# A change to a kernel

A Trainium2 kernel in Tile for eight cores. Each change is traced through the code before it is run; then its result is given, and at the end why.

## The inputs

From the reference program:

~~~python
kernel_name = 'mk_macaron_d1_jaxref_r8_f5131b'
~~~

The reference program's inputs, by name, type and shape, before any split over the cores:

~~~text
L0_attn_hidden_states: bfloat16 [4, 512, 256]
L0_attn_w_qkv: bfloat16 [768, 256]
L0_attn_w_o: bfloat16 [256, 256]
L0_ffn_Wg: bfloat16 [256, 8]
L0_ffn_w1: bfloat16 [8, 256, 1024]
L0_ffn_w2: bfloat16 [8, 1024, 256]
~~~

## The kernel

This version passes the check below.

~~~python
import ml_dtypes
import numpy as np
import concourse.bass as bass
import concourse.tile as tile
from concourse import mybir
from concourse.libnrt import (
    CoreAddress,
    get_dma_mask_from_physical,
    logical_to_physical_core_id,
)
F32 = mybir.dt.float32
BF = mybir.dt.bfloat16
ALU = mybir.AluOpType
AF = mybir.ActivationFunctionType
AX = mybir.AxisListType
E = 8
NS = 88
HOT = 2
TS = 7 * NS
PIECES = [(q, min(128, TS - q)) for q in range(0, TS, 128)] + [(TS, NS)]
CAP = 640.0
NEG = -30000.0
def input_shard_spec():
    return {"L0_attn_hidden_states": (("core_a", "core_b"), None, None)}
def _tables():
    p = np.arange(128)
    us = (p[:, None] < p[None, :]).astype(np.float32)
    tri = np.where(p[None, :] <= p[:, None], 0.0, NEG)
    j = np.arange(NS)[None, :]
    bf = np.concatenate(
        [
            np.eye(128),
            1024.0 * np.eye(128) - us,
            tri,
            j - p[:, None],
            j - p[:, None] - 128,
            -np.ones((128, 128)),
            np.ones((128, 128)),
        ],
        axis=1,
    )
    core = np.zeros((8, 128, 44), np.float32)
    for c in range(8):
        b, h = c // 2, c % 2
        own = [4 * b + h, 4 * b + 3 - h]
        glob = [4 * (r // 2) + (r % 2 if t == 0 else 3 - r % 2) for r in range(8) for t in range(2)]
        for t in range(2):
            core[c, :, t * 16 : (t + 1) * 16] = [
                float(g < own[t] and not (t == 1 and g == own[0])) for g in glob
            ]
        core[c, :, 32] = h
        core[c, :, 33] = 1 - h
        core[c, :, 34] = 0.0 if h else NEG
        core[c, :, 35] = NEG if h else 0.0
        core[c, :, 36] = -((p % 32) == 16).astype(np.float32)
        core[c, :, 37] = p
        core[c, :, 38] = p + 128
        core[c, :, 39] = 1e-5
    return bf.astype(ml_dtypes.bfloat16), core
def _route(arm, rank):
    dst = logical_to_physical_core_id(arm.logical - arm.logical % 8 + rank, arm.node_id_4)
    a = CoreAddress.from_physical(dst)
    return dict(pid=a.pnc, routing_id=a.rid, dma_engine_mask=get_dma_mask_from_physical(arm.pa.phys, dst))
def kernel(tc: tile.TileContext, ins: dict, outs: list) -> None:
    nc = tc.nc
    x_d = ins["L0_attn_hidden_states"]
    wqkv_d = ins["L0_attn_w_qkv"]
    wo_d = ins["L0_attn_w_o"]
    wg_d = ins["L0_ffn_Wg"]
    w1_d = ins["L0_ffn_w1"]
    w2_d = ins["L0_ffn_w2"]
    out = outs[0]
    tb_np, core_np = _tables()
    tb_d = nc.inline_tensor(tb_np, name="tb")
    core_d = nc.inline_tensor(core_np, name="coretab")
    V, S, P, G = nc.vector, nc.scalar, nc.tensor, nc.gpsimd
    from contextlib import ExitStack
    with ExitStack() as st:
        const = st.enter_context(tc.sbuf_pool(name="const", bufs=1))
        wk = st.enter_context(tc.sbuf_pool(name="wk", bufs=2))
        ps = st.enter_context(tc.psum_pool(name="ps", bufs=1))
        turns = {}
        def bank(ring, shape, dt):
            k = turns[ring] = turns.get(ring, -1) + 1
            return ps.tile(shape, dt, tag=f"A{ring[k % len(ring)]}", bufs=1, name="pA")
        def pA(shape, dt=F32):
            return bank((0, 1, 2, 3, 4, 5), shape, dt)
        pA6 = pA
        def pM(shape, dt=F32):
            return bank((0, 1, 2), shape, dt)
        def pX(shape, dt=F32):
            return bank((3, 4, 5), shape, dt)
        def pC(shape, dt=F32):
            return ps.tile(shape, dt, tag="C", bufs=2, name="pC")
        fin = const.tile([128, 8, 2, 256], BF, name="fin")
        cntR = [const.tile([1, 8, 16], F32, name=f"cntR{i}") for i in range(2)]
        recvT = const.tile([128, 2, 256], BF, name="recvT")
        wB = [const.tile([128, 2048], BF, name=f"wB{e}") for e in range(E)]
        cc = st.enter_context(
            tc.collective(
                replica_groups=[list(range(8))],
                shared_outs=[fin[:], cntR[0][:], cntR[1][:], recvT[:]] + [w[:] for w in wB[2:]],
                sems=13,
            )
        )
        S.preload_act_table_set("natural_log_exp_and_others")
        pid = nc.sync.partition_id()
        h = pid % 2
        xt = const.tile([128, 2, 256], BF, name="xt")
        nc.sync.dma_start(xt[:, 0, :], x_d[0, bass.ds(h * 128, 128), :])
        nc.sync.dma_start(xt[:, 1, :], x_d[0, bass.ds(384 - h * 128, 128), :])
        tb = const.tile([128, tb_np.shape[1]], BF, name="tb")
        nc.scalar.dma_start(tb[:], tb_d[:, :])
        wg = const.tile([128, 2, E], BF, name="wg")
        nc.scalar.dma_start(wg[:], wg_d[:, :].rearrange("(c p) e -> p c e", p=128))
        ct = const.tile([128, 44], F32, name="ct")
        wA = [const.tile([128, 2048], BF, name=f"wA{e}") for e in range(E)]
        w1 = [[w[e][:, 0:1024].rearrange("p (c f) -> p c f", c=2) for w in (wA, wB)] for e in range(E)]
        w2 = [[w[e][:, 1024:2048].rearrange("p (k d) -> p k d", k=4) for w in (wA, wB)] for e in range(E)]
        wqkv = const.tile([128, 6, 256], BF, name="wqkv")
        wo = const.tile([128, 2, 256], BF, name="wo")
        loads = []
        def load(eng, e, own, hh):
            half = hh if own == 0 else 1 - hh
            loads.append(eng.dma_start(w1[e][own], w1_d[e, :, bass.ds(half * 512, 512)].rearrange("(c p) f -> p c f", p=128)))
            loads.append(eng.dma_start(w2[e][own], w2_d[e, bass.ds(half * 512, 512), :].rearrange("(k p) d -> p k d", p=128)))
        load(nc.sync, 0, 0, h)
        load(nc.sync, 0, 1, h)
        load(nc.sync, 1, 0, h)
        nc.sync.dma_start(ct[:], core_d[bass.ds(pid, 1), :, :].rearrange("o p f -> (o p) f"))
        load(nc.sync, 2, 0, h)
        load(nc.sync, 1, 1, h)
        for e in range(3, E):
            load(nc.sync, e, 0, h)
        for k in range(12, len(loads)):
            tc.add_manual_dep(
                loads[k].ins,
                loads[k - 3].ins.name,
                mybir.DependencyInfo(mybir.DependencyClass.Sync, mybir.DependencyReason.DATA),
                reason="leave the queues free for the sends",
            )
        def load_attention(after):
            for d in (
                nc.sync.dma_start(wqkv[:], wqkv_d[:, :].rearrange("(a p) f -> p a f", p=128)),
                nc.sync.dma_start(wo[:], wo_d[:, :].rearrange("(a p) f -> p a f", p=128)),
            ):
                tc.add_manual_dep(
                    d.ins,
                    after.ins.name,
                    mybir.DependencyInfo(mybir.DependencyClass.Sync, mybir.DependencyReason.DATA),
                    reason="behind the expert weights",
                )
        def send_weights(es):
            for arm in tc.SwitchCoreId([mybir.EngineType.Pool], n=128):
                rt = _route(arm, (arm.logical % 8) ^ 1)
                for e in es:
                    cc.remote_dma(wB[e][:], wA[e][:], remote_sem=cc.sems[5 + e], **rt)
                for e in es:
                    cc.wait_inc(cc.sems[5 + e], bin(rt["dma_engine_mask"]).count("1"), acquire=[wB[e][:]])
        ident = tb[:, 0:128]
        A0 = tb[:, 128:256]
        tri = tb[:, 256:384]
        iota = [tb[:, 384 + t * NS : 384 + (t + 1) * NS] for t in range(2)]
        o = 384 + 2 * NS
        nones = tb[:, o : o + 128]
        ones = tb[:, o + 128 : o + 256]
        eps = const.tile([128, 1], F32, name="eps")
        V.memset(eps[:], 1e-5)
        limit = const.tile([1, 1], F32, name="limit")
        V.memset(limit[:], 256.0 - NS)
        onesf = const.tile([1, 128], F32, name="onesf")
        V.memset(onesf[:], 1.0)
        ncs = const.tile([128, E], F32, name="ncs")
        pcs = pC([128, E])
        for c in range(2):
            P.matmul(pcs[:], lhsT=nones, rhs=wg[:, c, :], start=c == 0, stop=c == 1)
        V.tensor_copy(ncs[:], pcs[:])
        wqp = const.tile([128, 2, 4, 128], BF, name="wqp")
        wkp = const.tile([128, 2, 4, 128], BF, name="wkp")
        wvT = const.tile([128, 2, 256], BF, name="wvT")
        woT = const.tile([128, 2, 256], BF, name="woT")
        va = const.tile([128, 4, 16, 17], BF, name="va")
        Mp = const.tile([128, 4, 4, 4, 32], BF, name="Mp")
        rep = [const.tile([128, 2, 8], F32, name=f"rep{i}") for i in range(2)]
        V.memset(wqp[:], 0.0)
        for i in range(2):
            V.memset(rep[i][:], 3.0e38)
        V.memset(wkp[:], 0.0)
        V.memset(va[:, :, :, 16:17], 1.0)
        V.memset(Mp[:], 0.0)
        def order(first, then):
            tc.add_manual_dep(
                then.ins,
                first.ins.name,
                mybir.DependencyInfo(mybir.DependencyClass.NoSync, mybir.DependencyReason.DATA),
                reason="program order",
            )
        def warm(n, first=None):
            if n:
                pw = pA([128, 512])
                for _ in range(n):
                    m = P.matmul(pw[:], lhsT=wqp[:, 0, 0, :], rhs=wqp[:, 0, :, :], start=True, stop=True)
                    if first is not None:
                        order(first, m)
        def stats():
            mv = wk.tile([128, 2, 2], F32, name="mv")
            rs = wk.tile([128, 2], F32, name="rs")
            def one(t, src):
                stt = wk.tile([128, 6], F32, name="stt")
                V.bn_stats(stt[:], src)
                V.bn_aggr(mv[:, t, :], stt[:])
                S.activation(rs[:, t : t + 1], mv[:, t, 1:2], AF.Ln, bias=eps)
                S.activation(rs[:, t : t + 1], rs[:, t : t + 1], AF.Exp, scale=-0.5)
            return mv, rs, one
        def normalise(t, src, dst, mv, rs):
            return V.tensor_scalar(dst[:, t, :], src[:, t, :], mv[:, t, 0:1], rs[:, t : t + 1], ALU.subtract, ALU.mult)
        def transpose_tile(t, src, dst, copy):
            pt = pA([128, 2, 128], BF)
            for c in range(2):
                P.transpose(pt[:, c, :], src[:, t, c * 128 : (c + 1) * 128], ident)
            copy(dst[:, :, t * 128 : (t + 1) * 128], pt[:])
        def moe_start():
            xT = wk.tile([128, 2, 256], BF, name="xT")
            plg = pC([128, 2, E])
            lg = wk.tile([128, 2, E], F32, name="lg")
            mv, rs, one = stats()
            plast = [None]
            def tile_(t, xb, src):
                transpose_tile(t, xb, xT, S.copy)
                for c in range(2):
                    plast[0] = P.matmul(plg[:, t, :], lhsT=xT[:, c, t * 128 : (t + 1) * 128], rhs=wg[:, c, :], start=c == 0, stop=c == 1)
                one(t, src)
                V.scalar_tensor_tensor(lg[:, t, :], ncs[:], mv[:, t, 0:1], plg[:, t, :], ALU.mult, ALU.add)
            return lg, mv, rs, tile_, plast
        def moe(i, xb, x_res, finish, hooks, start):
            T = f"m{i}"
            lg, mv, rs, _, plast = start
            warm(3, plast[0])
            mx = wk.tile([128, 2, 8], F32, name="mx")
            lgr = wk.tile([128, 2, E], F32, name="lgr")
            un = wk.tile([128, 2, E], BF, name="un")
            xn = wk.tile([128, 2, 256], BF, name="xn")
            for t in range(2):
                V.max(mx[:, t, :], lg[:, t, :])
            V.tensor_copy(rep[i][:, :, 0:2], mx[:, :, 0:2])
            for t in range(2):
                V.match_replace(lgr[:, t, :], rep[i][:, t, :], lg[:, t, :], -3.0e38)
            sel = V.tensor_scalar(un[:], lgr[:], -2.9e38, None, ALU.is_gt)
            for t in range(2):
                order(sel, normalise(t, xb, xn, mv, rs))
            pcum = pA([128, 3, 2, E])
            P.matmul(pcum[:, 0, 0, :], lhsT=A0, rhs=un[:, 0, :], start=True, stop=True)
            P.matmul(pcum[:, 0, 1, :], lhsT=A0, rhs=un[:, 1, :], start=True, stop=False)
            P.matmul(pcum[:, 0, 1, :], lhsT=nones, rhs=un[:, 0, :], start=False, stop=True)
            P.matmul(pcum[0:1, 1, :, :], lhsT=nones[:, 0:1], rhs=un[:], start=True, stop=True)
            for t in range(2):
                P.matmul(pcum[0:1, 2, 0, :], lhsT=nones[:, 0:1], rhs=un[:, t, :], start=t == 0, stop=t == 1)
            rk = wk.tile([128, 2, E], BF, name="rk")
            V.tensor_copy(rk[:], pcum[:, 0, :, :])
            warm(2)
            cnt = const.tile([1, 16], F32, name="cnt" + T)
            S.activation(cnt[:], pcum[0:1, 1, :, :].rearrange("p t e -> p (t e)"), AF.Copy, bias=128.0)
            over = const.tile([1, E + 1], F32, name="over" + T)
            S.activation(over[:, 0:E], pcum[0:1, 2, 0, :], AF.Relu, bias=limit[:], accum_out=over[:, E : E + 1])
            flag = nc.values_load(over[:, E : E + 1].bitcast(mybir.dt.int32))
            inc = cc.remote_dma_broadcast_einops(cntR[i][:], cnt[:], remote_sem=cc.sems[i], repeat="R p f -> S p R f")
            cc.wait_inc(cc.sems[i], inc, acquire=[cntR[i][:]])
            Gh = wk.tile([128, 2, E, NS], BF, name="Gh", bufs=1)
            for q in range(2):
                for t in range(2):
                    onehot = V.tensor_tensor(
                        Gh[:, t, q * 4 : q * 4 + 4, :],
                        iota[t].unsqueeze(1).to_broadcast([128, 4, NS]),
                        rk[:, t, q * 4 : q * 4 + 4].unsqueeze(2).to_broadcast([128, 4, NS]),
                        ALU.is_equal,
                    )
            W = V if i == 0 else G
            if "sends" in hooks:
                hooks["sends"]()
            xg = wk.tile([128, 2, E, NS], BF, name="xg", bufs=1)
            for q in range(2):
                for c in range(2):
                    pg = pA([128, 4, NS])
                    for t in range(2):
                        P.matmul(pg[:], lhsT=xn[:, t, c * 128 : (c + 1) * 128], rhs=Gh[:, t, q * 4 : q * 4 + 4, :], start=t == 0, stop=t == 1)
                    if c == 0:
                        S.copy(xg[:, c, q * 4 : q * 4 + 4, :], pg[:])
                    else:
                        V.tensor_copy(xg[:, c, q * 4 : q * 4 + 4, :], pg[:])
            ex = wk.tile([128, 2, E], F32, name="ex")
            sm = wk.tile([128, 2], F32, name="sm")
            W.tensor_tensor(ex[:], lg[:], mx[:, :, 0:1].to_broadcast([128, 2, E]), ALU.subtract)
            for t in range(2):
                S.activation(ex[:, t, :], ex[:, t, :], AF.Exp, scale=rs[:, t : t + 1], accum_out=sm[:, t : t + 1])
            gate = wk.tile([128, 2, E], F32, name="gate")
            lpos = wk.tile([128, 2, E], F32, name="lpos")
            gpos = wk.tile([128, 2, E], F32, name="gpos")
            pr = wk.tile([1, 2, E, 16], F32, name="pr")
            def gates():
                order(onehot, V.reciprocal(sm[:], sm[:]))
                W.tensor_tensor(gate[:], ex[:], sm[:].unsqueeze(2).to_broadcast([128, 2, E]), ALU.mult)
                W.tensor_scalar(gate[:], gate[:], 0.5, None, ALU.mult)
                W.tensor_tensor(lpos[:], rk[:], ct[:, 37:39].unsqueeze(2).to_broadcast([128, 2, E]), ALU.add)
                for t in range(2):
                    W.tensor_tensor(
                        pr[:, t, :, :],
                        cntR[i][:].rearrange("o r (t e) -> o e (r t)", e=E),
                        ct[0:1, t * 16 : (t + 1) * 16].unsqueeze(1).to_broadcast([1, E, 16]),
                        ALU.mult,
                    )
            NP = len(PIECES)
            ysb = [wk.tile([128, 256], BF, name=f"ysb{p}", bufs=1) for p in range(NP)]
            GT = wk.tile([128, 2, NP, 128], BF, name="GT", bufs=1)
            yT = wk.tile([128, 2, TS], BF, name="yT", bufs=1)
            hTs = {}
            last = [None]
            def up(e, hf):
                if hf == 0:
                    hTs[e] = wk.tile([128, 8, NS], BF, name="hT", bufs=3)
                ph = pA([128, 4, NS])
                for f in range(4):
                    for c in range(2):
                        P.matmul(ph[:, f, :], lhsT=w1[e][hf][:, c, f * 128 : f * 128 + 128], rhs=xg[:, c, e, :], start=c == 0, stop=c == 1)
                if hf == 0:
                    last[0] = S.activation(hTs[e][:, 0:4, :], ph[:], AF.Relu)
                else:
                    V.tensor_scalar(hTs[e][:, 4:8, :], ph[:], 0.0, None, ALU.max)
            def down(e):
                py = pA([128, 2, NS])
                for c in range(2):
                    for f in range(8):
                        P.matmul(py[:, c, :], lhsT=w2[e][f // 4][:, f % 4, c * 128 : (c + 1) * 128], rhs=hTs[e][:, f, :], start=f == 0, stop=f == 7)
                S.copy(yT[:, :, e * NS : (e + 1) * NS], py[:])
            def turn(p):
                q, n = PIECES[p]
                py = pA([128, 2, 128], BF)
                for c in range(2):
                    P.transpose(py[0:n, c, :], yT[:, c, q : q + n], ident)
                V.tensor_copy(ysb[p][0:n, :], py[0:n, :, :].rearrange("s c d -> s (c d)"))
            def down_last(e):
                py = pA([NS, 256])
                for f in range(8):
                    P.matmul(py[:], lhsT=hTs[e][:, f, :], rhs=w2[e][f // 4][:, f % 4, :], start=f == 0, stop=f == 7)
                S.copy(ysb[NP - 1][0:NS, :], py[:])
            acc = [None, None]
            Gw = wk.tile([128, 2, E, NS], BF, name="Gw", bufs=1)
            def weights():
                off = wk.tile([1, 16], F32, name="off")
                V.tensor_reduce(off[:], pr[:].rearrange("o t e k -> o (t e) k"), AX.X, ALU.add)
                poff = pA([128, 2, E])
                P.matmul(poff[:].rearrange("p t e -> p (t e)"), lhsT=onesf[:], rhs=off[:], start=True, stop=True)
                V.tensor_tensor(gpos[:], poff[:], lpos[:], ALU.add)
                V.scalar_tensor_tensor(gate[:], gpos[:], CAP, gate[:], ALU.is_lt, ALU.mult)
            def gweights(t, q):
                Q = slice(q * 4, q * 4 + 4)
                W.tensor_tensor(Gw[:, t, Q, :], Gh[:, t, Q, :], gate[:, t, Q].unsqueeze(2).to_broadcast([128, 4, NS]), ALU.mult)
            def gtrans(t, ps_):
                pgt = pA([128, len(ps_), 128], BF)
                G2 = Gw[:, t, :, :].rearrange("p e s -> p (e s)")
                n = 128 if ps_[-1] < NP - 1 else NS
                for j, p in enumerate(ps_):
                    q = PIECES[p][0]
                    P.transpose(pgt[0:n, j, :], G2[:, q : q + n], ident)
                S.copy(GT[0:n, t, ps_[0] : ps_[-1] + 1, :], pgt[0:n, :, :])
            def combine(p):
                n = PIECES[p][1]
                for t in range(2):
                    if acc[t] is None:
                        acc[t] = pC([128, 256])
                    P.matmul(acc[t][:], lhsT=GT[0:n, t, p, :], rhs=ysb[p][0:n, :], start=p == 0, stop=p == NP - 1)
            def overflow():
                with tc.If(flag > 0):
                    xnT = wk.tile([128, 2, 256], BF, name="xnT", bufs=1)
                    for t in range(2):
                        transpose_tile(t, xn, xnT, S.copy)
                    mk = wk.tile([128, 2, E], F32, name="mk", bufs=1)
                    V.tensor_scalar(mk[:], lpos[:], NS - 0.5, None, ALU.is_gt)
                    V.tensor_tensor(mk[:], mk[:], gate[:], ALU.mult)
                    ov = wk.tile([1, E], F32, name="ov", bufs=1)
                    V.scalar_tensor_tensor(ov[:], iota[0][0:1, 0:E], 1.0 / 1024, over[:, 0:E], ALU.mult, ALU.add)
                    om = wk.tile([1, 8], F32, name="om", bufs=1)
                    oi = wk.tile([1, 8], mybir.dt.uint32, name="oi", bufs=1)
                    V.max(om[:], ov[:])
                    V.max_index(oi[:], om[:], ov[:])
                    og = wk.tile([1, E], F32, name="og", bufs=1)
                    oc = wk.tile([1, 1], F32, name="oc", bufs=1)
                    on = wk.tile([1, 1], mybir.dt.int32, name="on", bufs=1)
                    V.tensor_scalar(og[:], over[:, 0:E], 0.5, None, ALU.is_gt)
                    V.tensor_reduce(oc[:], og[:], AX.X, ALU.add)
                    V.tensor_copy(on[:], oc[:])
                    count = nc.values_load(on[:], min_val=0, max_val=E)
                    with tc.For_i(0, count, 1) as k:
                        e = nc.values_load(
                            oi[:, bass.ds(k, 1)].bitcast(mybir.dt.int32),
                            engines=[mybir.EngineType.SP, mybir.EngineType.DVE],
                            min_val=0,
                            max_val=E - 1,
                        )
                        u1 = wk.tile([128, 2, 1024], BF, name="u1", bufs=1)
                        u2 = wk.tile([128, 8, 256], BF, name="u2", bufs=1)
                        nc.sync.dma_start(u1[:], w1_d[bass.ds(e, 1), :, :].rearrange("o (c p) f -> p (o c) f", p=128))
                        nc.sync.dma_start(u2[:], w2_d[bass.ds(e, 1), :, :].rearrange("o (k p) d -> p (o k) d", p=128))
                        me = wk.tile([128, 2], F32, name="me", bufs=1)
                        V.tensor_copy(me[:].unsqueeze(2), mk[:, :, bass.ds(e, 1)])
                        hO = wk.tile([128, 8, 256], BF, name="hO", bufs=1)
                        for q in range(4):
                            ph = pA([128, 2, 256])
                            for f in range(2):
                                for c in range(2):
                                    P.matmul(ph[:, f, :], lhsT=u1[:, c, (q * 2 + f) * 128 : (q * 2 + f + 1) * 128], rhs=xnT[:, c, :], start=c == 0, stop=c == 1)
                            S.activation(hO[:, q * 2 : q * 2 + 2, :], ph[:], AF.Relu)
                        for t in range(2):
                            py = pA([128, 256])
                            for f in range(8):
                                P.matmul(py[:], lhsT=hO[:, f, t * 128 : (t + 1) * 128], rhs=u2[:, f, :], start=f == 0, stop=f == 7)
                            yO = wk.tile([128, 256], BF, name="yO", bufs=1)
                            S.activation(yO[:], py[:], AF.Copy, scale=me[:, t : t + 1])
                            P.matmul(acc[t][:], lhsT=ident, rhs=yO[:], start=False, stop=True, skip_group_check=True)
            late = i == 0
            GW, TA, TB, C0 = (2, 3, 5, 5) if late else (0, 2, 3, 4)
            todo = []
            done = 0
            up(0, 0)
            up(0, 1)
            for e in range(E):
                if e + 1 < E:
                    up(e + 1, 0)
                    if not late:
                        up(e + 1, 1)
                if e == 0:
                    gates()
                if e >= C0:
                    for p in todo:
                        combine(p)
                    todo = []
                while done < NP - 1 and PIECES[done][0] + PIECES[done][1] <= e * NS:
                    turn(done)
                    todo.append(done)
                    done += 1
                if e + 1 < E:
                    down(e)
                else:
                    down_last(e)
                if late and e + 1 < E:
                    up(e + 1, 1)
                if e == GW:
                    weights()
                    gweights(0, 0)
                    if not late:
                        gweights(1, 0)
                        gweights(0, 1)
                        gweights(1, 1)
                elif late and GW < e < GW + 4:
                    gweights(*[None, (1, 0), (0, 1), (1, 1)][e - GW])
                if e == TA:
                    gtrans(0, [0, 1])
                    gtrans(1, [0, 1])
                if e == TB:
                    gtrans(0, [2, 3, 4])
                    gtrans(1, [2, 3, 4])
                    gtrans(0, [5])
                    gtrans(1, [5])
                if e in hooks:
                    hooks[e](last[0])
            for p in todo:
                combine(p)
            combine(NP - 1)
            overflow()
            for t in range(2):
                finish(t, acc[t])
        def attn_weights(js, pA=pA):
            for j in js:
                dst = (wqp, wkp, wvT, woT)[j]
                pt = pA([128, 2, 256], BF)
                for c in range(2):
                    for a in range(2):
                        src = wo[:, a, :] if j == 3 else wqkv[:, j * 2 + a, :]
                        P.transpose(pt[:, c, a * 128 : (a + 1) * 128], src[:, c * 128 : (c + 1) * 128], ident)
                if j < 2:
                    dv = dst[:].rearrange("p c g (r j) -> p (c g r) j", j=32)[:, :, 0:16]
                    sv = pt[:].rearrange("p c (n j) -> p (c n) j", j=16)
                    if j == 0:
                        S.mul(dv, sv, 0.25)
                    else:
                        S.copy(dv, sv)
                else:
                    S.copy(dst[:], pt[:])
        x1 = const.tile([128, 2, 256], F32, name="x1")
        mv1, rs1, one1 = stats()
        def fin1(t, acc):
            V.tensor_tensor(x1[:, t, :], acc[:], xt[:, t, :], ALU.add)
            one1(t, x1[:, t, :])
        with tc.manual_schedule(engines={mybir.EngineType.Pool}):
            start = moe_start()
            for t in range(2):
                start[3](t, xt, xt[:, t, :])
            moe(0, xt, xt, fin1, {"sends": lambda: send_weights(range(2, E)), 5: load_attention}, start)
        xn1 = const.tile([128, 2, 256], BF, name="xn1")
        xn1T = const.tile([128, 2, 256], BF, name="xn1T")
        lo, hi = (0, 1), (2, 3)
        def bias(rs_, pool=None):
            pb = {}
            for r in rs_:
                pb[r] = (pool or pA)([128, 4, 128])
                P.matmul(pb[r][:], lhsT=ident, rhs=tri.unsqueeze(1).to_broadcast([128, 4, 128]), start=True, stop=False, skip_group_check=True)
            return pb
        attn_weights((0, 1))
        pb0 = bias(lo, pC)
        warm(4)
        for t in range(2):
            normalise(t, x1, xn1, mv1, rs1)
            transpose_tile(t, xn1, xn1T, S.copy if t == 0 else V.tensor_copy)
        for arm in tc.SwitchCoreId([mybir.EngineType.Pool], n=128):
            rt = _route(arm, (arm.logical % 8) ^ 1)
            cc.remote_dma(recvT[:], xn1T[:], remote_sem=cc.sems[2], **rt)
            cc.wait_inc(cc.sems[2], bin(rt["dma_engine_mask"]).count("1"), acquire=[recvT[:]])
        qT = const.tile([128, 4, 256], BF, name="qT")
        kT = const.tile([128, 4, 4, 128], BF, name="kT")
        negone = ct[:, 36:37]
        def kproj(half, gg, pA=pA):
            srcT = xn1T if half == 0 else recvT
            pk = pA([128, 2, 256])
            for g2 in range(2):
                for c in range(2):
                    P.matmul(pk[:, g2, :], lhsT=wkp[:, c, gg * 2 + g2, :], rhs=srcT[:, c, :], start=c == 0, stop=c == 1)
            dk = kT[:, gg * 2 : gg * 2 + 2, half * 2 : half * 2 + 2, :].rearrange("p g t k -> p g (t k)")
            if half == 0:
                V.tensor_scalar(dk, pk[:], negone, None, ALU.add)
            else:
                S.activation(dk, pk[:], AF.Identity, bias=negone)
        def vproj(half, pA=pA):
            srcT = xn1T if half == 0 else recvT
            pv = pA([128, 2, 256])
            for t in range(2):
                for c in range(2):
                    P.matmul(pv[:, t, :], lhsT=srcT[:, c, t * 128 : (t + 1) * 128], rhs=wvT[:, c, :], start=c == 0, stop=c == 1)
            S.copy(va[:, half * 2 : half * 2 + 2, :, 0:16], pv[:].rearrange("p t (n j) -> p t n j", j=16))
        def qproj(gg):
            pq = pA([128, 2, 256])
            for g2 in range(2):
                for c in range(2):
                    P.matmul(pq[:, g2, :], lhsT=wqp[:, c, gg * 2 + g2, :], rhs=xn1T[:, c, :], start=c == 0, stop=c == 1)
            S.copy(qT[:, gg * 2 : gg * 2 + 2, :], pq[:])
        for gg in range(2):
            kproj(0, gg)
            qproj(gg)
        X_, Y_ = slice(0, 128), slice(128, 256)
        mT = const.tile([128, 4, 4], F32, name="mT")
        qV = const.tile([128, 4, 128], BF, name="qV")
        kV = const.tile([128, 4, 128], BF, name="kV")
        vaV = const.tile([128, 16, 17], BF, name="vaV")
        hp = nc.gpsimd.partition_id() % 2
        vK = 3 - hp
        vQ = (1 - hp) * 128
        G.tensor_copy(qV[:], qT[:, :, bass.ds(vQ, 128)])
        def sbank(r, masked, pool=pM):
            if masked:
                return bias((r,), pool)[r]
            return pool([128, 4, 128])
        def run(*jobs):
            for g in range(4):
                for pb, r, lq, kt_, masked in jobs:
                    R = slice(32 * r, 32 * r + 32)
                    P.matmul(pb[:, g, :], lhsT=lq(R, g), rhs=kt_(R, g), start=not masked, stop=(g == 3) if masked else True, skip_group_check=masked)
        def top(pb, dst, r):
            V.tensor_reduce(dst(r), pb[:], AX.X, ALU.max)
        def turn_max(n):
            pm = pM([128, 4, 128], BF)
            for g in range(4):
                P.transpose(pm[:, g, :], Mp[:, n, g, :, :].rearrange("p r j -> p (r j)"), ident)
            return pm
        def qaug(n, pm, src):
            dst = const.tile([128, 4, 128], BF, name=f"qa{n}")
            V.tensor_tensor(dst[:], pm[:], src, ALU.add)
            return dst
        def xjob(r, kt_, qa):
            return (pX([128, 4, 128]), r, kt_, lambda R, g: qa[R, g, :], False)
        def expo(job, masked):
            PT = wk.tile([128, 4, 128], BF, name="PT", bufs=12)
            S.activation(PT[:], job[0][:], AF.Exp)
            if masked:
                G.affine_select(PT[:], PT[:], pattern=[[0, 4], [1, 128]], compare_op=ALU.is_ge, fill=0.0, base=0, channel_multiplier=-1)
            return PT
        def pv(o, r, *pts):
            for g in range(4):
                hd = 4 * g + r
                for n, (PT, vr) in enumerate(pts):
                    P.matmul(o.o[:, hd, :], lhsT=PT[:, g, :], rhs=vr(hd), start=n == 0, stop=n == len(pts) - 1)
        class Acc:
            def __init__(self):
                self.bank = pC([128, 512])
                self.o = self.bank[:, 0:272].rearrange("p (n j) -> p n j", j=17)
            def hot(self, n):
                for _ in range(n):
                    P.matmul(self.bank[:, 272:512], lhsT=wqp[:, 0, 0, :], rhs=wqp[:, 0, :, :].rearrange("p g r -> p (g r)")[:, 0:240], start=True, stop=True, skip_group_check=True)
        def kt(n):
            return lambda R, g: kT[R, g, n, :]
        def qt(sl):
            return lambda R, g: qT[R, g, sl]
        def vrow(n):
            return lambda hd: va[:, n, hd, :]
        def mdst(n):
            return lambda r: Mp[:, n, :, r, 16]
        kVf = lambda R, g: kV[R, g, :]
        qVf = lambda R, g: qV[R, g, :]
        mY = lambda r: mT[:, :, r]
        oS = const.tile([128, 2, 16, 17], F32, name="oS")
        oW = const.tile([128, 2, 16, 17], F32, name="oW")
        mX = const.tile([128, 4, 4], F32, name="mX")
        al = const.tile([128, 4, 4, 4], F32, name="al")
        ET = mybir.EngineType
        def scaled(eng, dst, src, n):
            eng.tensor_tensor(dst, src, al[:, n, :, :].rearrange("p g r -> p (g r)").unsqueeze(2).to_broadcast([128, 16, 17]), ALU.mult)
        vV = lambda hd: vaV[:, hd, :]
        with tc.manual_schedule(engines={ET.PE, ET.DVE, ET.Activation, ET.Pool}):
            turns[(0, 1, 2, 3, 4, 5)] = 5
            turns[(0, 1, 2)] = turns[(3, 4, 5)] = 2
            run(*[(pb0[r], r, qt(Y_), kt(1), True) for r in lo])
            b1 = {r: sbank(r, True, pA6) for r in hi}
            run(*[(b1[r], r, qt(Y_), kt(1), True) for r in hi])
            b2 = {r: sbank(r, False, pA6) for r in range(4)}
            for rs_ in (lo, hi):
                run(*[(b2[r], r, qt(Y_), kt(0), False) for r in rs_])
            attn_weights((2, 3), pC)
            for r in lo:
                top(pb0[r], mdst(1), r)
            for r in hi:
                top(b1[r], mdst(1), r)
            kproj(1, 0, pC)
            kproj(1, 1, pC)
            G.tensor_copy(kV[:].unsqueeze(2), kT[:, :, bass.ds(vK, 1), :])
            bx = {r: sbank(r, True) for r in lo}
            run(*[(bx[r], r, qt(X_), kt(0), True) for r in lo])
            vproj(0, pC)
            for r in range(4):
                top(b2[r], mY, r)
            V.tensor_tensor(Mp[:, 1, :, :, 16], Mp[:, 1, :, :, 16], mT[:], ALU.max)
            pm = turn_max(1)
            bx[2] = sbank(2, True)
            top(bx[0], mdst(0), 0)
            qaY = qaug(1, pm, qT[:, :, Y_])
            top(bx[1], mdst(0), 1)
            yx, yy, xx, vv, pp = {}, {}, {}, {}, {}
            j = {r: xjob(r, kt(0), qaY) for r in lo}
            run(*j.values())
            for r in lo:
                yx[r] = expo(j[r], False)
            vproj(1, pC)
            G.tensor_copy(vaV[:].unsqueeze(1), va[:, bass.ds(vK, 1), :, :])
            oY = Acc()
            def step(r, sb, lq, kS, masked, dst, kX, qa, xmask, res):
                jx = xjob(r ^ 1, kX, qa)
                run((sb, r, lq, kS, masked), jx)
                res[r ^ 1] = expo(jx, xmask)
                return lambda: top(sb, dst, r)
            for r in hi:
                step(r, bx.get(r) or sbank(r, True), qt(X_), kt(0), True, mdst(0), kt(0), qaY, False, yx)()
            oY.hot(HOT)
            t_ = step(0, sbank(0, False), qVf, kVf, False, mdst(2), kt(1), qaY, True, yy)
            pm = turn_max(0)
            t_()
            qaX = qaug(0, pm, qT[:, :, X_])
            step(1, sbank(1, False), qVf, kVf, False, mdst(2), kt(1), qaY, True, yy)()
            oY.hot(HOT)
            step(2, sbank(2, False), qVf, kVf, False, mdst(2), kt(1), qaY, True, yy)()
            pv(oY, 1, (yx[1], vrow(0)), (yy[1], vrow(1)))
            step(3, sbank(3, False), qVf, kVf, False, mdst(2), kt(1), qaY, True, yy)()
            pv(oY, 0, (yx[0], vrow(0)), (yy[0], vrow(1)))
            t_ = step(0, sbank(0, False), qt(Y_), kt(2), False, mY, kt(0), qaX, True, xx)
            pm = turn_max(2)
            t_()
            qaV = qaug(2, pm, qV[:])
            oY.hot(HOT)
            step(1, sbank(1, False), qt(Y_), kt(2), False, mY, kt(0), qaX, True, xx)()
            pv(oY, 3, (yx[3], vrow(0)), (yy[3], vrow(1)))
            step(2, sbank(2, False), qt(Y_), kt(2), False, mY, kt(0), qaX, True, xx)()
            pv(oY, 2, (yx[2], vrow(0)), (yy[2], vrow(1)))
            step(3, sbank(3, False), qt(Y_), kt(2), False, mY, kt(0), qaX, True, xx)()
            V.tensor_tensor(mT[:], mT[:], Mp[:, 1, :, :, 16], ALU.max)
            V.scalar_tensor_tensor(Mp[:, 3, :, :, 16], Mp[:, 2, :, :, 16], ct[:, 35:36], mT[:], ALU.add, ALU.max)
            oY.hot(HOT)
            oX = Acc()
            j = {r: xjob(r, kVf, qaV) for r in lo}
            run(*j.values())
            for r in lo:
                vv[r] = expo(j[r], False)
            V.scalar_tensor_tensor(mX[:], Mp[:, 2, :, :, 16], ct[:, 34:35], Mp[:, 0, :, :, 16], ALU.add, ALU.max)
            V.tensor_tensor(al[:, 1, :, :], Mp[:, 1, :, :, 16], Mp[:, 3, :, :, 16], ALU.subtract)
            V.tensor_tensor(al[:, 0, :, :], Mp[:, 0, :, :, 16], mX[:], ALU.subtract)
            V.scalar_tensor_tensor(al[:, 2, :, :], Mp[:, 2, :, :, 16], ct[:, 34:35], mX[:], ALU.add, ALU.subtract)
            V.scalar_tensor_tensor(al[:, 3, :, :], Mp[:, 2, :, :, 16], ct[:, 35:36], Mp[:, 3, :, :, 16], ALU.add, ALU.subtract)
            S.activation(al[:], al[:], AF.Exp)
            pm = turn_max(3)
            qaP = qaug(3, pm, qT[:, :, Y_])
            scaled(V, oS[:, 1, :, :], oY.o, 1)
            pv(oX, 1, (xx[1], vrow(0)))
            pv(oX, 0, (xx[0], vrow(0)))
            j = {r: xjob(r, kVf, qaV) for r in hi}
            run(*j.values())
            for r in hi:
                vv[r] = expo(j[r], False)
            pv(oX, 3, (xx[3], vrow(0)))
            pv(oX, 2, (xx[2], vrow(0)))
            scaled(V, oS[:, 0, :, :], oX.o, 0)
            oV = Acc()
            j = {r: xjob(r, kt(2), qaP) for r in lo}
            run(*j.values())
            for r in lo:
                pp[r] = expo(j[r], False)
            for r in range(4):
                pv(oV, r, (vv[r], vV))
            j = {r: xjob(r, kt(2), qaP) for r in hi}
            run(*j.values())
            for r in hi:
                pp[r] = expo(j[r], False)
        attn = const.tile([128, 2, 256], BF, name="attn")
        rc = const.tile([128, 2, 16], F32, name="rc")
        attnT = const.tile([128, 2, 256], BF, name="attnT")
        x2 = const.tile([128, 2, 256], F32, name="x2")
        x2b = const.tile([128, 2, 256], BF, name="x2b")
        def project(t):
            V.reciprocal(rc[:, t, :], oS[:, t, :, 16])
            V.tensor_tensor(
                attn[:, t, :].rearrange("p (n j) -> p n j", j=16), oS[:, t, :, 0:16], rc[:, t, :].unsqueeze(2).to_broadcast([128, 16, 16]), ALU.mult
            )
            transpose_tile(t, attn, attnT, S.copy)
            pos[t] = pA([128, 256])
            for c in range(2):
                P.matmul(pos[t][:], lhsT=attnT[:, c, t * 128 : (t + 1) * 128], rhs=woT[:, c, :], start=c == 0, stop=c == 1)
        pos = [None, None]
        scaled(V, oW[:, 0, :, :], oV.o, 2)
        V.tensor_tensor(oS[:, 0, :, :], oS[:, 0, :, :], oW[:, 0, :, :], ALU.add)
        scaled(V, oW[:, 1, :, :], oV.o, 3)
        V.tensor_tensor(oS[:, 1, :, :], oS[:, 1, :, :], oW[:, 1, :, :], ALU.add)
        oP = Acc()
        start2 = moe_start()
        for r in range(4):
            pv(oP, r, (pp[r], vrow(2)))
        project(0)
        V.tensor_tensor(oS[:, 1, :, :], oP.o, oS[:, 1, :, :], ALU.add)
        project(1)
        for t in range(2):
            V.tensor_tensor(x2b[:, t, :], pos[t][:], x1[:, t, :], ALU.add)
            start2[3](t, x2b, x2b[:, t, :])
        for t in range(2):
            V.tensor_tensor(x2[:, t, :], pos[t][:], x1[:, t, :], ALU.add)
        G.memset(fin[:, 1:8, :, :], 0.0)
        def fin2(t, acc):
            V.tensor_tensor(fin[:, 0, t, :], acc[:], x2[:, t, :], ALU.add)
            for arm in tc.SwitchCoreId([mybir.EngineType.Pool], n=128):
                r = arm.logical % 8
                if r:
                    cc.remote_dma(fin[:, r, t, :], fin[:, 0, t, :], remote_sem=cc.sems[3 + t], **_route(arm, 0))
                else:
                    tot = 0
                    for q in range(1, 8):
                        src = logical_to_physical_core_id(arm.logical + q, arm.node_id_4)
                        tot += bin(get_dma_mask_from_physical(src, arm.pa.phys)).count("1")
                    cc.wait_inc(cc.sems[3 + t], tot, acquire=[fin[:, :, t, :]])
        moe(1, x2b, x2, fin2, {}, start2)
        ov = out[:, :, :].rearrange("b (t p) d -> p b t d", p=128)
        for t in range(2):
            with tc.If(pid == 0):
                for hh in range(2):
                    tt = hh if t == 0 else 3 - hh
                    nc.sync.dma_start(ov[:, :, tt, :], fin[:, hh::2, t, :])
~~~

## The check

Each version is built for the chip and then run in the instruction-level simulator with its race detector on. The run must end, and the outputs must be finite and agree with the reference within bounds. A version can fail by a data race, a semaphore race, a deadlock, NaN or inf, wrong values, a read of memory that it has not written, or a refusal by the build. The simulator fills memory that was never written with NaN and refuses most reads of bytes that still belong to an earlier tile. Tile gives a tile its slot at its first write; tiles of one tag take their slots in the order in which the code first writes them, while other ready work may be reordered; a deadlock over slots is found when the kernel is built. The race detector takes semaphore waits and drains, with what follows from them, as order. Queue order serves between TensorE's matmuls and transposes, except in the row-tile case below; on another engine it does not order a compute instruction's write after an earlier compute instruction's read, whatever the distance. It also counts as data races, when nothing orders them, two engines on one PSUM bank and 32-partition quadrant, reads included; two matmuls from different row tiles of one tiling mode into one bank and quadrant; and two Pool instructions in which different Q7 cores both read or both write the same 16 partitions, the cores being counted from each operand's start partition. A wait on an engine's compute instruction covers its earlier compute instructions. Most reads of SBUF or PSUM bytes last written under another tensor's name are refused, padding included.

## Change 1, to the kernel above

~~~diff
--- before.py
+++ after.py
@@ -15,7 +15,6 @@
 AX = mybir.AxisListType
 E = 8
 NS = 88
-HOT = 2
 TS = 7 * NS
 PIECES = [(q, min(128, TS - q)) for q in range(0, TS, 128)] + [(TS, NS)]
 CAP = 640.0
@@ -557,11 +556,14 @@
             if masked:
                 return bias((r,), pool)[r]
             return pool([128, 4, 128])
-        def run(*jobs):
+        def run(*jobs, idle=None):
             for g in range(4):
                 for pb, r, lq, kt_, masked in jobs:
                     R = slice(32 * r, 32 * r + 32)
                     P.matmul(pb[:, g, :], lhsT=lq(R, g), rhs=kt_(R, g), start=not masked, stop=(g == 3) if masked else True, skip_group_check=masked)
+                if idle is not None:
+                    R = slice(64, 128) if jobs[0][1] < 2 else slice(0, 64)
+                    P.matmul(idle.bank[:, 272:400], lhsT=wqp[R, 0, 0, :], rhs=wqp[R, 0, 1, :], start=True, stop=True, skip_group_check=True)
         def top(pb, dst, r):
             V.tensor_reduce(dst(r), pb[:], AX.X, ALU.max)
         def turn_max(n):
@@ -641,27 +643,25 @@
             qaY = qaug(1, pm, qT[:, :, Y_])
             top(bx[1], mdst(0), 1)
             yx, yy, xx, vv, pp = {}, {}, {}, {}, {}
+            oY = Acc()
             j = {r: xjob(r, kt(0), qaY) for r in lo}
-            run(*j.values())
+            run(*j.values(), idle=oY)
             for r in lo:
                 yx[r] = expo(j[r], False)
             vproj(1, pC)
             G.tensor_copy(vaV[:].unsqueeze(1), va[:, bass.ds(vK, 1), :, :])
-            oY = Acc()
             def step(r, sb, lq, kS, masked, dst, kX, qa, xmask, res):
                 jx = xjob(r ^ 1, kX, qa)
-                run((sb, r, lq, kS, masked), jx)
+                run((sb, r, lq, kS, masked), jx, idle=oY)
                 res[r ^ 1] = expo(jx, xmask)
                 return lambda: top(sb, dst, r)
             for r in hi:
                 step(r, bx.get(r) or sbank(r, True), qt(X_), kt(0), True, mdst(0), kt(0), qaY, False, yx)()
-            oY.hot(HOT)
             t_ = step(0, sbank(0, False), qVf, kVf, False, mdst(2), kt(1), qaY, True, yy)
             pm = turn_max(0)
             t_()
             qaX = qaug(0, pm, qT[:, :, X_])
             step(1, sbank(1, False), qVf, kVf, False, mdst(2), kt(1), qaY, True, yy)()
-            oY.hot(HOT)
             step(2, sbank(2, False), qVf, kVf, False, mdst(2), kt(1), qaY, True, yy)()
             pv(oY, 1, (yx[1], vrow(0)), (yy[1], vrow(1)))
             step(3, sbank(3, False), qVf, kVf, False, mdst(2), kt(1), qaY, True, yy)()
@@ -670,7 +670,6 @@
             pm = turn_max(2)
             t_()
             qaV = qaug(2, pm, qV[:])
-            oY.hot(HOT)
             step(1, sbank(1, False), qt(Y_), kt(2), False, mY, kt(0), qaX, True, xx)()
             pv(oY, 3, (yx[3], vrow(0)), (yy[3], vrow(1)))
             step(2, sbank(2, False), qt(Y_), kt(2), False, mY, kt(0), qaX, True, xx)()
@@ -678,10 +677,9 @@
             step(3, sbank(3, False), qt(Y_), kt(2), False, mY, kt(0), qaX, True, xx)()
             V.tensor_tensor(mT[:], mT[:], Mp[:, 1, :, :, 16], ALU.max)
             V.scalar_tensor_tensor(Mp[:, 3, :, :, 16], Mp[:, 2, :, :, 16], ct[:, 35:36], mT[:], ALU.add, ALU.max)
-            oY.hot(HOT)
             oX = Acc()
             j = {r: xjob(r, kVf, qaV) for r in lo}
-            run(*j.values())
+            run(*j.values(), idle=oX)
             for r in lo:
                 vv[r] = expo(j[r], False)
             V.scalar_tensor_tensor(mX[:], Mp[:, 2, :, :, 16], ct[:, 34:35], Mp[:, 0, :, :, 16], ALU.add, ALU.max)
@@ -696,7 +694,7 @@
             pv(oX, 1, (xx[1], vrow(0)))
             pv(oX, 0, (xx[0], vrow(0)))
             j = {r: xjob(r, kVf, qaV) for r in hi}
-            run(*j.values())
+            run(*j.values(), idle=oX)
             for r in hi:
                 vv[r] = expo(j[r], False)
             pv(oX, 3, (xx[3], vrow(0)))
@@ -704,13 +702,13 @@
             scaled(V, oS[:, 0, :, :], oX.o, 0)
             oV = Acc()
             j = {r: xjob(r, kt(2), qaP) for r in lo}
-            run(*j.values())
+            run(*j.values(), idle=oV)
             for r in lo:
                 pp[r] = expo(j[r], False)
             for r in range(4):
                 pv(oV, r, (vv[r], vV))
             j = {r: xjob(r, kt(2), qaP) for r in hi}
-            run(*j.values())
+            run(*j.values(), idle=oV)
             for r in hi:
                 pp[r] = expo(j[r], False)
         attn = const.tile([128, 2, 256], BF, name="attn")
~~~

### Trace

1. The hunks in order.
 - `HOT = 2` is removed.
 - `run` gains `idle=None`. With an accumulator given, each of the four `g` trips adds one matmul into `idle.bank[:, 272:400]`, with K = 64 from `wqp` rows 64..127 or 0..63.
 - `oY = Acc()` moves above the first `yx` run, which gets `idle=oY`. `step` passes `idle=oY`, and the first two `oY.hot(HOT)` calls go.
 - The third `oY.hot(HOT)`, before the `xx` step 1, goes.
 - The fourth `hot`, before `oX = Acc()`, goes. The `vv` lo run gets `idle=oX`.
 - The `vv` hi run gets `idle=oX`.
 - Both `pp` runs get `idle=oV`.
 - Touched resources: PSUM tag `C` (2 slots), `wqp` reads and the PE queue. No hand-written semaphore changes.

2. Names. Is `HOT` or `hot` still used? All four `oY.hot(HOT)` calls are deleted. The method `hot(self, n)` stays without using `HOT`. `step` closes over `oY`, which is bound before `step` is called. No name is missing.

3. Operands of the new matmul. `lhsT=wqp[R, 0, 0, :]` is [64,128] and `rhs=wqp[R, 0, 1, :]` is [64,128], both bf16 and starting at partition 0 or 64. The output is [128,128] fp32, bytes 1088..1599 of a 2 KiB bank. Start partitions 0 and 64 are among the row positions the Trainium skill's TensorE page allows. `wqp` is zeroed by `V.memset(wqp[:], 0.0)` and filled by `attn_weights((0, 1))` before the block, so nothing unwritten is read. The operand is legal.

4. Row choice. In `step(r, ...)` the jobs are r and r^1, both in the same half. For r = 0 or 1, the jobs use rows 0..63 and the idle matmul rows 64..127. For r = 2 or 3, the jobs use rows 64..127 and the idle matmul rows 0..63. The lo and hi lists follow the same rule. The idle row tile therefore changes whenever the half changes.

5. Can `start=True` in the idle matmul spoil an open sum? It clears the written bits of the whole bank, though not its data. `pv` issues its two matmuls for one `hd` consecutively, `start=n == 0` and then `stop`, with no `run` inside. No `oY`, `oX` or `oV` sum is open across an idle matmul. Columns 0:272 keep their data, and columns 272:400 are never read, since `scaled` takes `o` only. Values are untouched by this.

6. Slots of tag `C`. The first-write order was vproj(0), vproj(1), oY, oX, oV. It is now vproj(0), oY, vproj(1), oX, oV.
 - vproj(1) needs the slot oY does not hold, which `S.copy` of an earlier projection frees.
 - oX needs vproj(1)'s slot, freed by its `S.copy`.
 - oV's first write is now the first idle matmul of the `pp` lo run. It needs oY's slot, freed by `scaled(V, oS[:, 1, :, :], oY.o, 1)`. That DVE instruction follows `qaP`, whose `pm = turn_max(3)` precedes the run on PE. All `pv(oY, ...)` also precede it.
 - oP takes oX's slot after `scaled(V, oS[:, 0, :, :], oX.o, 0)`.

 No wait points backward, so no deadlock arises.

7. Do idle writes meet a reader in the same bank? oY's last idle write is in `xx` step 3, before `scaled` of oY. oX's last is in the `vv` hi run, before `scaled` of oX. oV's are before its `scaled` calls. Tile orders PE against DVE by bank through semaphores, so cross-engine PSUM use closes.

8. Do idle writes meet other PE writes in the same bank? Inside one run, the four idle matmuls use the same row tile, so queue order serves. `pv` uses K = 128, another tiling mode, and writes other columns.

9. Across runs the row tile changes while the bank stays. Take the `yy` part:
 - `step(1, sbank(1, False), ...)` issues idle matmuls with `R = slice(64, 128)` into oY's bank, columns 272:400.
 - The next lines on PE are `step(2, sbank(2, False), ...)`, with `R = slice(0, 64)` into the same columns. The `oY.hot(HOT)` that stood between these steps is deleted.

 Both are 64-row tiles with 128 output columns, at positions 64 and 0. That is one tiling mode, different row tiles, and the same bank in all four quadrants. The check counts such a pair as a data race unless something orders it.

10. Does any wait order the last idle matmul of step 1 before the first of step 2? Step 2's new tiles are `sbank(2)` and `xjob(3)`.
 - `pM` goes round banks 0, 1, 2. The calls are s0, `turn_max(0)`, s1, s2, so s2 takes s0's bank. Its wait is on `top` of s0, which saw only step 0's matmuls.
 - `pX` goes round banks 3, 4, 5 with one call per step. Step 2's tile takes the bank of the hi step r = 3. Its wait is on that `expo`, which is older still.
 - The operands `qV`, `kV`, `qaY` and `kT` were ready earlier. `wqp` is long finished.

 None of these waits covers step 1's idle matmul at g = 3, the last PE instruction of that step. The new matmul itself has only PE predecessors in the oY tile.

11. Does Tile insert a wait of its own? For two TensorE instructions in one bank it relies on queue order alone, and two writes from different row tiles into one bank are the stated exception. The Trainium skill's PSUM page says different row tiles may not access one bank at the same time, that software must keep them apart, and that the error is raised or sums go silently wrong.

12. Between the two idle matmuls stand 32-row job matmuls at rows 64 and 96, of another tiling mode. Could they serve as order? They write other banks and carry no wait on the first idle matmul. The Trainium skill does not say that a change of mode drains the array, and the check names only waits and drains as order. This remains the one opening for a pass.

13. Other places. The `yx` lo run (rows 64..127) and the following hi steps (rows 0..63) repeat the pattern, with `vproj(1)` between. oX is written by the lo and hi runs. There the hi run's second `pX` tile reuses the first lo job's bank, and that wait covers PE only up to that job's g = 3 matmul, not the idle matmul after it. oV is alike. The `yy` to `xx` change, step 3 to step 0, flips the rows too.

14. Weighing. Values, slots, names and operands close. The remaining fault is in oY's bank: idle matmuls from row tiles 64 and 0 with no semaphore between them, clearest from step 1 to step 2 of `yy`. It lies in the program order itself, so it does not depend on a schedule. The forecast is a data race, with some doubt over how the intervening 32-row matmuls are treated.

Verdict before the run: it fails with a data race (chance of passing: 27 in 100).

### Result

The version failed with a data race.

~~~text
concourse.bass_interp.WorkerRaceCondition: Worker process crashed during simulation: 1 (exit code 1), 2 (exit code 1)
Worker 1 raised bass_rust.PsumBankConflict: PSUM bank conflict (core 0): PE WRITE(pC_2779) and the earlier PE WRITE(pC_2779) both use PSUM bank 1, partitions 0-31, and nothing orders them: the earlier instruction is PE instruction #853 and engine PE is only synchronized with PE instructions through #827. PSUM collision: two Tensor Engine matmuls from different row tiles (stationary operands at SBUF partitions 64 and 0, tiling mode 64x128) write the same PSUM bank quadrant (partitions 0-127 and 0-127) without ordering. The PE array runs different row tiles of one tiling mode concurrently; on tr [cut]
Prior Instruction I-2793 :  PE Matmult out=[dt.float32@pC_2779_set+272:[[512, 128], [1, 128]]] in=[dt.bfloat16@wqp_171_set+65664:[[1024, 64], [1, 128]], dt.bfloat16@wqp_171_set+65536:[[1024, 64], [1, 128]]] start_tensor_calc=True stop_tensor_calc=True tile_size=(64, 128) tile_position=(64, 0) ldweights=False  layer=timed_kernel
Current Instruction I-2808 :  PE Matmult out=[dt.float32@pC_2779_set+272:[[512, 128], [1, 128]]] in=[dt.bfloat16@wqp_171_set+128:[[1024, 64], [1, 128]], dt.bfloat16@wqp_171_set:[[1024, 64], [1, 128]]] start_tensor_calc=True stop_tensor_calc=True tile_size=(64, 128) tile_position=(0, 0) ldweights=False  layer=timed_kernel
Prior Instruction Traceback:
File "kernel.py", line 648, in kernel
run(*j.values(), idle=oY)
File "kernel.py", line 566, in run
P.matmul(idle.bank[:, 272:400], lhsT=wqp[R, 0, 0, :], rhs=wqp[R, 0, 1, :], start=True, stop=True, skip_group_check=True)
~~~

## Trying a fix

Step 13 names this pair: I-2793 (PE instruction #853, position 64) from the `yx` lo run and I-2808 (position 0), likely a hi step's idle matmul, in `pC_2779`, bank 1; PE is synchronized only through #827. The repair gives each row tile its own output quadrants.

~~~diff
--- before.py
+++ after.py
@@ -563,6 +563,6 @@
                     P.matmul(pb[:, g, :], lhsT=lq(R, g), rhs=kt_(R, g), start=not masked, stop=(g == 3) if masked else True, skip_group_check=masked)
                 if idle is not None:
-                    R = slice(64, 128) if jobs[0][1] < 2 else slice(0, 64)
-                    P.matmul(idle.bank[:, 272:400], lhsT=wqp[R, 0, 0, :], rhs=wqp[R, 0, 1, :], start=True, stop=True, skip_group_check=True)
+                    R, O = (slice(64, 128), slice(0, 64)) if jobs[0][1] < 2 else (slice(0, 64), slice(64, 128))
+                    P.matmul(idle.bank[O, 272:400], lhsT=wqp[R, 0, 0, 0:64], rhs=wqp[R, 0, 1, :], start=True, stop=True, skip_group_check=True)
         def top(pb, dst, r):
             V.tensor_reduce(dst(r), pb[:], AX.X, ALU.max)
~~~

Rows 64..127 now write only partitions 0..63, and rows 0..63 only partitions 64..127, so no quadrant receives both row tiles, in `oY`, `oX` or `oV`. The idle rows stay in use, and bank, slots and columns 272:400 stay as they were. New is the 64x64 mode with output starting at partition 64; a refusal of that position, or a later fault hidden by the first, remains possible but unlikely. Chance of passing: 85 in 100.

The patched version passed the check.

The run confirms that giving each row tile its own output quadrants clears the reported race, with `oY`, `oX` and `oV` mended by the one line; the patched version was not run on a chip. This cures the fault and adds no wait. It gives up half of each idle matmul's output partitions, 64 of 128. The words "likely a hi step's idle matmul" rest on the program order, since the traceback of I-2808 is not shown.

## Why change 1 failed

The check's text and the PSUM page decide it: different row tiles of one tiling mode may not write one bank and quadrant unordered. Before the change, the filler was `hot`, whose K = 128 makes no 64-row tiles.

A chip can raise an error too: for such writes running at once, the page gives error 1004, measured from four fp32 columns. Whether this pair overlaps in time there was not tried.

The trace in hindsight. The forecast was right. Steps 9 to 11 decided it. One detail is false: step 5 gives `pv` two matmuls per `hd`, which holds for oY only; for oX and oV there is one, with `start` and `stop` both set. Its conclusion, that no sum is open across an idle matmul, stands. The pair reported is the one that step 13 lists in passing, earlier than the `yy` pair that step 14 calls clearest. The result settles step 12's doubt for the checker: intervening matmuls of another mode do not order the pair. It does not settle it for the chip. Step 13's further places, oX and oV, were not reported in the failing run, which stopped earlier; the patched version changes them by the same line, so no run tested them alone.

To carry over. When matmuls take fewer than 128 rows, list for each PSUM bank and quadrant the row tiles of one tiling mode that write it, and give each row tile its own bank or its own output quadrants unless a wait or a drain, not queue order or matmuls in between, separates them.
